# A change to a kernel

A Trainium2 kernel in raw Bass. Each change is traced through the code before it is run; then its result is given, and at the end why.

## The inputs

The reference program's inputs, by name, type and shape:

~~~text
x: float32 [64, 128, 256]
adj: float32 [64, 128, 128]
nodemask: float32 [64, 128]
L0_gnn_Wqk: float32 [256, 512]
L0_gnn_Wv: float32 [256, 256]
L0_ffn_W_gate: float32 [256, 8]
L0_ffn_b_gate: float32 [8]
L0_ffn_W_thr: float32 [256, 1]
L0_ffn_b_thr: float32 [1]
L0_ffn_W_exp: float32 [8, 256, 256]
L0_ffn_b_exp: float32 [8, 256]
L1_gnn_W1: float32 [256, 256]
L1_gnn_b1: float32 [256]
L1_gnn_W2: float32 [256, 256]
L1_gnn_b2: float32 [256]
L1_gnn_W3: float32 [256, 256]
L1_gnn_b3: float32 [256]
L1_ffn_expert_weights: float32 [2048, 2]
L1_ffn_expert_indices: int32 [2048, 2]
L1_ffn_w1: float32 [8, 256, 1024]
L1_ffn_w2: float32 [8, 1024, 256]
~~~

## The kernel

This version passes the check below. Parts that the changes do not touch are left out, as marked.

~~~python
from contextlib import ExitStack
import concourse.bass as bass
from concourse import mybir
ALU = mybir.AluOpType
ACT = mybir.ActivationFunctionType
AX = mybir.AxisListType
F32 = mybir.dt.float32
F32R = mybir.dt.float32r
I32 = mybir.dt.int32
P = 128
# ... lines 11 to 16 stand in the diff
        self.n, self.half, self.par = n, half, par
    def plus(self, k):
        total = self.par + k
        return Graph(self.n + k, self.half + total // 2, total % 2)
def wait_from(eng, sem, value):
    if not (isinstance(value, int) and value <= 0):
        eng.wait_ge(sem, value)
def pairs_of_graphs(eng, body, first, last):
    with eng.Fori(first // 2, last // 2) as half:
        for par in range(2):
            body(Graph(half * 2 + par, half, par))
def split_product(pe, out, lhs, rhs, first, last):
# ... lines 29 to 31 left out
    return pe.matmul(out, lhs_hi, rhs_hi, start=False, stop=last)
def build(nc, x, adj, nodemask, Wqk, Wv, W_gate, b_gate, W_thr, b_thr, W_exp, b_exp,
          W1, b1, W2, b2, W3, b3, moe_weights, moe_indices, moe_w1, moe_w2, out):
    B, N, D = x.shape
    A = Wqk.shape[1] // 2
    E = W_gate.shape[1]
    ME, _, F = moe_w1.shape
    T, TOP = moe_indices.shape
    KD = D // P
    KF = F // P
    TT = T // P
    SLOTS = 256
# ... lines 44 to 52 left out
    with ctx:
        def sb(name, shape, dt=F32, stack=ctx):
            return stack.enter_context(nc.sbuf_tensor(name, shape, dt))
        sems = {}
        def sem(name):
            if name not in sems:
                sems[name] = ctx.enter_context(nc.semaphore(name))
            return sems[name]
        bank = [ctx.enter_context(nc.psum_tensor(f"bank{i}", [P, 512], F32)) for i in range(8)]
# ... lines 62 to 73 left out
        gate_bias = sb("gate_bias", [P, E + 1])
        bexp = sb("bexp", [E, D])
        b12 = sb("b12", [P, 2 * KD])
# ... lines 77 to 80 left out
        p_all = sb("p_all", [P, B])
# ... lines 82 to 91 left out
        tiles_f = sb("tiles_f", [P, TILES])
        slot_f = sb("slot_f", [P, NG])
# ... lines 94 to 101 stand in the diff
        rstd = sb("rstd", [P, 1])
        statsb = sb("statsb", [P, 6])
# ... lines 104 to 109 left out
        xT_lo = [sb(f"xT_lo{i}", [P, D], F32R) for i in range(2)]
        yT_hi = sb("yT_hi", [P, D], F32R)
# ... lines 112 to 134 stand in the diff
        adjTs = [sb(f"adjTs{i}", [P, P]) for i in range(2)]
        sup = [sb(f"sup{i}", [P, D]) for i in range(3)]
        hid = [sb(f"hid{i}", [P, D]) for i in range(2)]
        hid_hi = [sb(f"hid_hi{i}", [P, D], F32R) for i in range(2)]
# ... lines 139 to 145 left out
        wrc = sb("wrc", [B, 1])
        prow = sb("prow", [B, P])
# ... lines 148 to 155 stand in the diff
        mxn = sb("mxn", [P, HALVES * D], F32, late)
        mT_hi = sb("mT_hi", [P, KD * SLOTS], F32R, late)
# ... lines 158 to 163 left out
        fy = [[sb(f"fy{i}_{k}", [P, D], F32, late) for k in range(TOP)] for i in range(2)]
        facc = [sb(f"facc{i}", [P, D], F32, late) for i in range(2)]
        fo = [sb(f"fo{i}", [P, D], F32, late) for i in range(2)]
        late.close()
        setup = ExitStack()
# ... lines 169 to 177 left out
        setup.close()
        mvh, mvl = (t[:, :].rearrange("p (k n) -> p k n", k=KD) for t in (mv_hi, mv_lo))
        gnh, gnl = (t[:, :].rearrange("p (l k n) -> p l k n", l=3, k=KD) for t in (gnn_hi, gnn_lo))
        HW = KD * F
# ... lines 182 to 191 left out
        def own_wait(eng, *waits):
            for s, v in waits:
# ... lines 194 to 209 stand in the diff
            _, mean_var, _, rs = bufs
            dve.wait_ge(sem(name + "_rstd"), n + 1)
            nc.vector.tensor_scalar(dst, src, mean_var[:, 0:1], rs[:, 0:1], ALU.subtract, ALU.mult).then_inc(
                sem(name + "_normed"), 1)
        LNA, LNB = (stats, mv, veps, rstd), (statsb, mvb, vepsb, rstdb)
        @block.sync
        def _(sp):
# ... lines 217 to 225 left out
            for l, w in enumerate((W1, W2, W3)):
# ... lines 227 to 230 left out
            sp.dma_start(gr[:, :, 0:E], W_gate.rearrange("(k p) n -> p k n", p=P)).then_inc(sem("gate_in"), 16)
            sp.dma_start(gr[:, :, E:E + 1], W_thr.rearrange("(k p) n -> p k n", p=P), allow_slow_non_contiguous=True).then_inc(sem("gate_in"), 16)
            sp.dma_start(gate_bias[:, 0:E], b_gate.partition_broadcast(P)).then_inc(sem("gate_in"), 16)
            sp.dma_start(gate_bias[:, E:E + 1], b_thr.partition_broadcast(P)).then_inc(sem("gate_in"), 16)
            sp.dma_start(bexp[:, :], b_exp).then_inc(sem("bias_in"), 16)
            sp.dma_start(b3_all[:, :], b3.partition_broadcast(P)).then_inc(sem("bias_in"), 16)
            for l, b in enumerate((b1, b2)):
                sp.dma_start(b12[:, l * KD:(l + 1) * KD], b.rearrange("(k p) -> p k", p=P), allow_slow_non_contiguous=True).then_inc(
# ... lines 239 to 247 left out
            def load1(g):
                wait_from(sp, sem("a_normed"), g.n - 1)
                sp.dma_start(xin[g.par][:, :], x[bass.ds(g.n, 1)].rearrange("o p d -> (o p) d")).then_inc(
                    sem(f"x_in{g.par}"), 16)
# ... lines 252 to 259 left out
                wait_from(sp, sem("x1_ready"), g.n - 1)
# ... lines 261 to 266 left out
            def step(g):
                load2(g.plus(2))
                store(g.plus(-2))
# ... lines 270 to 312 left out
            def load3(g):
                wait_from(sp, sem("f1"), g.n - 1)
                sp.dma_start(fx[g.par][:, :], out[bass.ds(g.n, 1)].rearrange("o p d -> (o p) d")).then_inc(
                    sem(f"fx_in{g.par}"), 16)
            def store3(g):
                sp.wait_ge(sem("f2"), g.n + 1)
                sp.dma_start(out[bass.ds(g.n, 1)].rearrange("o p d -> (o p) d"), fo[g.par][:, :]).then_inc(
# ... lines 320 to 331 left out
        def _(pool):
# ... lines 333 to 349 left out
            norm_rstd(pool, LNA, "a", 0)
            with pool.Fori(1, B) as n:
# ... lines 352 to 379 stand in the diff
                    norm_rstd(pool, LNB, "d", g.n)
            def route(c):
                own_wait(pool, (sem("scattered"), c * (16 * TOP)))
                pool.dma_start(sx[:, :], out[bass.ds(c, 1)].rearrange("o p d -> (o p) d")).then_inc(
                    sem("sx_in"), 16)
                nc.gpsimd.tensor_copy(sidx[:, :], slot_i[:, bass.ds(c * TOP, TOP)]).then_inc(sem("sidx_ready"), 1)
            def scatter(c):
                own_wait(pool, (sem("sx_in"), (c + 1) * 16), (sem("sidx_ready"), c + 1))
                for k in range(TOP):
                    nc.gpsimd.indirect_dma_start(
# ... lines 390 to 396 stand in the diff
            for par in range(2):
                pool.wait_ge(sem(f"x3_out{par}"), 16 * (TT // 2))
            pool.wait_ge(sem("slots_zeroed"), 16 * TILES * HALVES)
            def routed_pair(half):
                g = Graph(half * 2, half, 0)
                step(g)
                route(half - LEAD // 2)
                step(g.plus(1))
                scatter(half - LEAD // 2)
            routed_pair(LEAD // 2)
# ... lines 407 to 416 stand in the diff
                for h in range(HALVES):
                    norm_rstd(pool, (LNA, LNB)[h], f"m{h}", j)
            def split_h(j):
                for q in range(KF // 2):
                    pool.wait_ge(sem("h_hi"), j * (KF // 2) + (q + 1))
                    nc.gpsimd.tensor_tensor(h_lo[:, q * 512:(q + 1) * 512], hf[q % 2][:, :],
                                            h_hi[:, q * 512:(q + 1) * 512].bitcast(F32),
                                            ALU.subtract).then_inc(sem("h_split"), 1)
# ... lines 425 to 434 left out
            def gather(g):
                own_wait(pool, (sem("f2"), g.n - 1))
                nc.gpsimd.tensor_copy(sidx[:, :], slot_i[:, bass.ds(g.n * TOP, TOP)]).then_inc(
                    sem("gidx_ready"), 1)
                own_wait(pool, (sem("gidx_ready"), g.n + 1))
                for k in range(TOP):
                    nc.gpsimd.indirect_dma_start(
                        out=fy[g.par][k][:, :], out_offset=None, in_=yg[:, :],
                        in_offset=bass.IndirectOffsetOnAxis(ap=sidx[:, k:k + 1], axis=0)).then_inc(
                        sem(f"fy_in{g.par}"), 16)
                own_wait(pool, (sem(f"fy_in{g.par}"), (g.half + 1) * (16 * TOP)))
# ... lines 446 to 449 left out
        def _(act):
            def copy_const(dst, src, name):
                return nc.scalar.copy(dst, src).then_inc(sem(name), 1)
            act.wait_ge(sem("experts_in"), 16 * E)
# ... lines 454 to 462 left out
            def first(g):
                act.wait_ge(sem("a_turned"), g.n + 1)
                wait_from(act, sem("qv_done"), g.n - 1)
                nc.scalar.copy(xT_hi[g.par][:, :], bank[g.par][:, 0:D]).then_inc(sem("a_hi"), 1)
                nc.scalar.copy(adjT_all[:, bass.ds(g.n * P, P)], bank[2 + g.par][:, 0:P]).then_inc(
# ... lines 468 to 470 left out
                nc.scalar.activation(adjTm[g.par][:, :], bank[2 + g.par][:, 0:P], ACT.Copy,
                                     scale=mcol[g.par][:, 0:1]).then_inc(sem("adjTm_ready"), 1)
            def second(g):
                act.wait_ge(sem("qv_done"), g.n + 1)
                nc.scalar.copy(v_all[:, bass.ds(g.n * D, D)], bank[4 + g.par][:, D:2 * D]).then_inc(
# ... lines 476 to 478 left out
                nc.scalar.copy(agg_sb[g.par][:, :], bank[6 + g.par][:, 0:D]).then_inc(sem("agg_kept"), 1)
            def both(g):
                first(g)
                second(g.plus(-1))
# ... lines 483 to 486 left out
            act.wait_ge(sem("wneg_ready"), 1)
            nc.scalar.activation(wrow[:, :], bank[0][0:B, 0:P], ACT.Exp, bias=wneg[:, 0:1],
# ... lines 489 to 496 stand in the diff
                nc.scalar.copy(sup[l][:, :], bank[6][:, 0:D]).then_inc(sem(f"sup{l}_kept"), 1)
# ... lines 498 to 506 stand in the diff
                wait_from(act, sem("experts_done"), 4 * (g.n - 1))
                nc.scalar.copy(xT_hi[g.par][:, :], bank[0][:, 0:D]).then_inc(sem("c_hi"), 1)
            def hi_b(g):
                act.wait_ge(sem("d_turned"), g.n + 1)
                wait_from(act, sem("sup0_done"), g.n)
                nc.scalar.copy(yT_hi[:, :], bank[1][:, 0:D]).then_inc(sem("d_hi"), 1)
# ... lines 513 to 520 stand in the diff
                    hi_b(one)
                if b2:
# ... lines 523 to 530 stand in the diff
                    relu(0, one)
                if b2:
                    keep_sup(2, two)
# ... lines 534 to 548 stand in the diff
                wait_from(act, sem("layer1_done"), 4 * j)
                nc.scalar.copy(mT_hi[:, :], bank[0][:, :]).then_inc(sem("m_hi"), 1)
                act.wait_ge(sem("w1_in"), (j + 1) * 16)
                for k in range(KD):
                    nc.scalar.copy(m1h[:, k, :], wraw[:, k * F:(k + 1) * F]).then_inc(sem("w1_hi"), 1)
            def middle(j):
                wait_from(act, sem("layer2_done"), j)
                act.wait_ge(sem("w2_in"), (j + 1) * 16)
                for q in range(2):
                    nc.scalar.copy(wsplit[:, 2 * HW + q * HW // 2:2 * HW + (q + 1) * HW // 2],
# ... lines 559 to 563 left out
            def keep_y(j):
                act.wait_ge(sem("layer2_done"), j + 1)
                wait_from(act, sem("y_out"), j * 16)
                nc.scalar.copy(my[:, :], bank[1][:, :]).then_inc(sem("y_ready"), 1)
# ... lines 568 to 579 left out
        def _(dve):
# ... lines 581 to 596 left out
            def running_sum(bufs, width):
                cur, shift = 0, 1
                while shift < width:
                    dve.wait_ge(sem("routed"), count)
                    src, dst = bufs[cur], bufs[1 - cur]
# ... lines 602 to 662 left out
            dve.wait_ge(sem("mv_hi"), 1)
# ... lines 664 to 675 left out
            def low_first(g):
                dve.wait_ge(sem("a_hi"), g.n + 1)
                wait_from(dve, sem("qv_done"), g.n - 1)
                nc.vector.tensor_tensor(xT_lo[g.par][:, :], bank[g.par][:, 0:D], xT_hi[g.par][:, :].bitcast(F32),
                                        ALU.subtract).then_inc(sem("a_split"), 1)
            def dot(g):
                dve.wait_ge(sem("v_kept"), g.n + 1)
                dve.wait_ge(sem("agg_kept"), g.n + 1)
                nc.vector.tensor_tensor_reduce(out=agg_sb[g.par][:, :], in0=bank[4 + g.par][:, 0:D],
                                               in1=agg_sb[g.par][:, :], scale=1.0, scalar=0.0, op0=ALU.mult,
                                               op1=ALU.add, accum_out=wcol[g.par][:, :]).then_inc(
                    sem("w_dotted"), 1)
                dve.wait_ge(sem("w_dotted"), g.n + 1)
                nc.vector.tensor_scalar(w_all[:, bass.ds(g.n, 1)], wcol[g.par][:, :],
                                        mask_all[:, bass.ds(g.n, 1)], INV, ALU.mult, ALU.mult).then_inc(sem("w_kept"), 1)
            def both(g, ahead=2):
# ... lines 692 to 694 left out
                if ahead >= 2:
                    stats_first(g.plus(2))
                if not isinstance(g.n, int) or g.n >= 2:
                    dot(g.plus(-2))
# ... lines 699 to 709 left out
            nc.vector.tensor_reduce(wmx[:, :], bank[0][0:B, 0:P], AX.X, ALU.max).then_inc(sem("wmx_ready"), 1)
            dve.wait_ge(sem("wmx_ready"), 1)
            nc.vector.tensor_scalar(wneg[:, :], wmx[:, :], -1.0, None, ALU.mult).then_inc(sem("wneg_ready"), 1)
            dve.wait_ge(sem("wexp_ready"), 1)
            nc.vector.reciprocal(wrc[:, :], wsm[:, :]).then_inc(sem("wrc_ready"), 1)
            dve.wait_ge(sem("wrc_ready"), 1)
            nc.vector.tensor_scalar(prow[:, :], wrow[:, :], wrc[:, 0:1], None, ALU.mult).then_inc(
                sem("prow_ready"), 1)
# ... lines 718 to 728 stand in the diff
            def norm_a(g):
                wait_from(dve, sem("c_turned"), g.n)
                norm_apply(dve, x1[g.par][:, :], xn[0][:, :], LNA, "c", g.n)
            def low_a(g):
                dve.wait_ge(sem("c_hi"), g.n + 1)
                wait_from(dve, sem("experts_done"), 4 * (g.n - 1))
                nc.vector.tensor_tensor(xT_lo[g.par][:, :], bank[0][:, 0:D], xT_hi[g.par][:, :].bitcast(F32),
                                        ALU.subtract).then_inc(sem("c_split"), 1)
            def low_b(g):
                dve.wait_ge(sem("d_hi"), g.n + 1)
                wait_from(dve, sem("sup0_done"), g.n)
                nc.vector.tensor_tensor(yT_lo[:, :], bank[1][:, 0:D], yT_hi[:, :].bitcast(F32),
# ... lines 741 to 778 stand in the diff
                    sem("gw_ready"), 1)
            def combine(g, c):
# ... lines 781 to 801 stand in the diff
            def norm_b(g):
                wait_from(dve, sem("d_turned"), g.n)
                norm_apply(dve, x2[g.par][:, :], xn[1][:, :], LNB, "d", g.n)
            def finish(g):
                dve.wait_ge(sem("x3_summed"), g.n + 1)
                dve.wait_ge(sem("x2b_ready"), g.n + 1)
                wait_from(dve, sem(f"x3_out{g.par}"), g.half * 16)
                nc.vector.tensor_tensor(xo[g.par][:, :], bank[7][:, 0:D], x2b[g.par][:, :], ALU.add).then_inc(
                    sem("x3_ready"), 1)
# ... lines 811 to 835 stand in the diff
                if a:
                    norm_b(g)
# ... lines 838 to 844 stand in the diff
            gate_start(Graph(0, 0, 0))
            gate_end(Graph(0, 0, 0))
            step(Graph(0, 0, 0), b1=False, b2=False)
            step(Graph(1, 0, 1), b2=False)
            pairs_of_graphs(dve, step, 2, B - 2)
            step(Graph(B - 2, B // 2 - 1, 0))
            step(Graph(B - 1, B // 2 - 1, 1), nxt=False)
            step(Graph(B, B // 2, 0), a=False, nxt=False)
            step(Graph(B + 1, B // 2, 1), a=False, nxt=False, b1=False)
# ... lines 854 to 861 left out
            def prepare(j):
                dve.wait_ge(sem("m_hi"), j + 1)
                nc.vector.tensor_tensor(mT_lo[:, :], bank[0][:, :], mT_hi[:, :].bitcast(F32),
                                        ALU.subtract).then_inc(sem("m_split"), 1)
                for k in range(KD):
                    dve.wait_ge(sem("w1_hi"), j * 2 + (k + 1))
                    last = nc.vector.tensor_tensor(m1l[:, k, :], wraw[:, k * F:(k + 1) * F],
                                                   m1h[:, k, :].bitcast(F32), ALU.subtract)
                last.then_inc(sem("w1_split"), 1)
            def middle(j):
                for q in range(2):
                    dve.wait_ge(sem("w2_hi"), j * 2 + (q + 1))
                    lo = 3 * HW + q * HW // 2
                    last = nc.vector.tensor_tensor(wsplit[:, lo:lo + HW // 2],
                                                   wraw[:, HW + q * HW // 2:HW + (q + 1) * HW // 2],
                                                   wsplit[:, lo - HW:lo - HW // 2].bitcast(F32), ALU.subtract)
                last.then_inc(sem("w2_split"), 1)
# ... lines 879 to 896 left out
            def add(g):
# ... lines 898 to 913 left out
        def _(pe):
# ... lines 915 to 924 left out
            for c in range(2):
                for a in range(KD):
                    for k in range(KD):
                        src = qkv_raw[:, k * 2 * A + c * A + a * P:k * 2 * A + c * A + (a + 1) * P]
                        last = nc.tensor.transpose(bank[3 + c][:, a * D + k * P:a * D + (k + 1) * P], src,
# ... lines 930 to 932 left out
            for k in range(KD):
                for a in range(KD):
                    last = nc.tensor.matmul(bank[5][:, k * D:(k + 1) * D],
# ... lines 936 to 940 left out
            def turn(g):
# ... lines 942 to 946 left out
                pe.wait_ge(sem(f"adj_in{g.par}"), (g.half + 1) * 16)
                wait_from(pe, sem("adjTm_ready"), g.n - 1)
                nc.tensor.transpose(bank[2 + g.par][:, 0:P], adjin[g.par][:, :], ident[:, :]).then_inc(
                    sem("a_turned"), 1)
            def products(g):
                pe.wait_ge(sem("a_split"), g.n + 1)
                wait_from(pe, sem("w_dotted"), g.n - 1)
                for k in range(KD):
                    s = slice(k * P, (k + 1) * P)
                    last = split_product(nc.tensor, bank[4 + g.par][:, :],
                                         (xT_hi[g.par][:, s], xT_lo[g.par][:, s]), (mvh[:, k, :], mvl[:, k, :]),
                                         k == 0, k == KD - 1)
                last.then_inc(sem("qv_done"), 1)
# ... lines 960 to 963 left out
            def both(g):
                turn(g)
                products(g.plus(-1))
# ... lines 967 to 975 left out
            def turn_a(g):
                pe.wait_ge(sem("c_normed"), g.n + 1)
                wait_from(pe, sem("c_split"), g.n)
                for k in range(KD):
                    last = nc.tensor.transpose(bank[0][:, k * P:(k + 1) * P], xn[0][:, k * P:(k + 1) * P],
                                               ident[:, :])
                last.then_inc(sem("c_turned"), 1)
            def turn_b(g):
                pe.wait_ge(sem("d_normed"), g.n + 1)
                wait_from(pe, sem("d_split"), g.n)
                for k in range(KD):
                    last = nc.tensor.transpose(bank[1][:, k * P:(k + 1) * P], xn[1][:, k * P:(k + 1) * P],
                                               ident[:, :])
# ... lines 989 to 995 stand in the diff
                                         (xT_hi[g.par][:, s], xT_lo[g.par][:, s]),
                                         (gate_hi[:, w], gate_lo[:, w]), k == 0, k == KD - 1)
# ... lines 998 to 1004 stand in the diff
                                     (exh[:, k, c * 512:(c + 1) * 512], exl[:, k, c * 512:(c + 1) * 512]),
                                     k == 0, k == KD - 1)
                if k == KD - 1:
                    last.then_inc(sem("experts_done"), 1)
            def turn_gw(g):
                pe.wait_ge(sem("gw_ready"), g.n + 1)
                nc.tensor.transpose(bank[2][0:E, P:2 * P], gw[:, :], ident[:, :]).then_inc(sem("gw_turned"), 1)
            def bias(g):
                pe.wait_ge(sem("gwT_kept"), g.n + 1)
                nc.tensor.matmul(bank[2][:, D:2 * D], gwT[:, :], bexp[:, :], start=True, stop=True).then_inc(
                    sem("bexp_done"), 1)
            def support(l, g):
                pe.wait_ge(sem("d_split" if l == 0 else f"hid{l - 1}_split"), g.n + 1)
# ... lines 1018 to 1021 left out
                else:
                    nxt = g.n + 2
                    pe.wait_ge(sem("sup0_kept"), min(nxt, B) if isinstance(nxt, int) else nxt)
                hi, lo = (yT_hi, yT_lo) if l == 0 else (hid_hi[l - 1], hid_lo[l - 1])
                for k in range(KD):
                    s = slice(k * P, (k + 1) * P)
                    last = split_product(nc.tensor, bank[6][:, 0:D], (hi[:, s], lo[:, s]),
                                         (gnh[:, l, k, :], gnl[:, l, k, :]), k == 0, k == KD - 1)
                last.then_inc(sem(f"sup{l}_done"), 1)
            def aggregate(l, g):
                pe.wait_ge(sem(f"sup{l}_kept"), g.n + 1)
# ... lines 1033 to 1035 left out
                else:
                    pe.wait_ge(sem("adjTs_ready"), g.n + 1)
                    wait_from(pe, sem("hid1_ready"), g.n)
                for c in range(KD):
                    last = nc.tensor.matmul(bank[7][:, c * P:(c + 1) * P], sup[l][:, c * P:(c + 1) * P],
                                            adjTs[g.par][:, :], start=True, stop=True)
                last.then_inc(sem(f"agg{l}_done"), 1)
            def last_sum(g):
# ... lines 1044 to 1046 left out
                nc.tensor.matmul(bank[7][:, 0:D], adjTs[g.par][:, :], sup[2][:, :], start=True,
                                 stop=True).then_inc(sem("x3_summed"), 1)
# ... lines 1049 to 1055 stand in the diff
                if a:
                    experts(g, 1, 0)
                if b1:
                    turn_b(one)
                if b2:
# ... lines 1061 to 1085 stand in the diff
            turn_a(Graph(0, 0, 0))
            gate(Graph(0, 0, 0))
            step(Graph(0, 0, 0), b1=False, b2=False)
            step(Graph(1, 0, 1), b2=False)
            pairs_of_graphs(pe, step, 2, B - 2)
            step(Graph(B - 2, B // 2 - 1, 0))
            step(Graph(B - 1, B // 2 - 1, 1), nxt=False)
            step(Graph(B, B // 2, 0), a=False, nxt=False)
            step(Graph(B + 1, B // 2, 1), a=False, nxt=False, b1=False)
            phase_end(pe, 3)
            def turn_tile(j):
# ... lines 1097 to 1099 left out
                for k in range(KD):
                    for h in range(HALVES):
                        last = nc.tensor.transpose(bank[0][:, k * SLOTS + h * P:k * SLOTS + (h + 1) * P],
                                                   mxn[:, h * D + k * P:h * D + (k + 1) * P], ident[:, :])
                last.then_inc(sem("m_turned"), 1)
            def layer1(j):
                pe.wait_ge(sem("m_split"), j + 1)
                pe.wait_ge(sem("w1_split"), j + 1)
                for q in range(KF // 2):
                    wait_from(pe, sem("gelu"), (j - 1) * 4 + (q + 1))
                    for m in (2 * q, 2 * q + 1):
                        for k in range(KD):
                            f, s = slice(m * P, (m + 1) * P), slice(k * SLOTS, (k + 1) * SLOTS)
                            last = split_product(nc.tensor, bank[2 + q][:, (m % 2) * SLOTS:(m % 2 + 1) * SLOTS],
                                                 (m1h[:, k, f], m1l[:, k, f]), (mT_hi[:, s], mT_lo[:, s]),
                                                 k == 0, k == KD - 1)
                    last.then_inc(sem("layer1_done"), 1)
            def layer2(j):
                pe.wait_ge(sem("w2_split"), j + 1)
                wait_from(pe, sem("y_ready"), j)
                for h in range(HALVES):
                    for m in range(KF):
# ... lines 1122 to 1124 left out
                        last = split_product(nc.tensor, bank[1][:, h * D:(h + 1) * D], (h_hi[:, s], h_lo[:, s]),
                                             (m2h[:, m, :], m2l[:, m, :]), m == 0, m == KF - 1)
                last.then_inc(sem("layer2_done"), 1)
# ... lines 1128 to 1155 left out
~~~

## The check

Each version is built for the chip and then run in the instruction-level simulator with its race detector on. The run must end, and the outputs must be finite and agree with the reference within bounds. A version can fail by a data race, a semaphore race, a deadlock, NaN or inf, wrong values, a read of memory that it has not written, or a refusal by the build. The simulator fills memory that was never written with NaN and refuses most reads of bytes that still belong to an earlier tile.

## Change 1, to the kernel above

~~~diff
--- before.py
+++ after.py
@@ -11,6 +11,7 @@
 EPS = 1e-5
 MAX_THRESHOLD = 0.25
 ENGINES = 5
+TINY = 1e-38
 EXPERT_BANK = (3, 4, 5, 4)
 class Graph:
     def __init__(self, n, half, par):
@@ -94,8 +95,22 @@
         slot_i = sb("slot_i", [P, NG], I32)
         texp_f = sb("texp_f", [P, TILES])
         texp_i = sb("texp_i", [P, TILES], I32)
+        phase1 = ExitStack()
+        adjin = [sb(f"adjin{i}", [P, P], F32, phase1) for i in range(2)]
+        adjTm = [sb(f"adjTm{i}", [P, P], F32, phase1) for i in range(2)]
+        agg_sb = [sb(f"agg_sb{i}", [P, D], F32, phase1) for i in range(2)]
+        mv_hi = sb("mv_hi", [P, KD * 2 * D], F32R, phase1)
+        mv_lo = sb("mv_lo", [P, KD * 2 * D], F32R, phase1)
+        phase1.close()
+        x1 = [sb(f"x1_{i}", [P, D]) for i in range(2)]
+        x2 = [sb(f"x2_{i}", [P, D]) for i in range(2)]
+        x2b = [sb(f"x2b_{i}", [P, D]) for i in range(2)]
+        xo = [sb(f"xo{i}", [P, D]) for i in range(2)]
+        pv = sb("pv", [P, D])
+        odd = sb("odd", [P, D])
+        even = sb("even", [P, D])
+        bias_sb = sb("bias_sb", [P, D])
         xin = [sb(f"xin{i}", [P, D]) for i in range(2)]
-        adjin = [sb(f"adjin{i}", [P, P]) for i in range(2)]
         stats = sb("stats", [P, 6])
         mv = sb("mv", [P, 2])
         veps = sb("veps", [P, 1])
@@ -112,23 +127,15 @@
         yT_lo = sb("yT_lo", [P, D], F32R)
         mcol = [sb(f"mcol{i}", [P, 1]) for i in range(2)]
         wcol = [sb(f"wcol{i}", [P, 1]) for i in range(2)]
-        adjTm = [sb(f"adjTm{i}", [P, P]) for i in range(2)]
-        agg_sb = [sb(f"agg_sb{i}", [P, D]) for i in range(2)]
-        x1 = [sb(f"x1_{i}", [P, D]) for i in range(2)]
-        x2 = [sb(f"x2_{i}", [P, D]) for i in range(2)]
-        x2b = [sb(f"x2b_{i}", [P, D]) for i in range(2)]
-        xo = [sb(f"xo{i}", [P, D]) for i in range(2)]
-        gl = sb("gl", [P, E + 1])
-        gmx = sb("gmx", [P, 1])
-        gx = sb("gx", [P, E + 1])
-        ge = sb("ge", [P, E + 1])
-        gden = sb("gden", [P, 2])
-        grec = sb("grec", [P, 2])
+        gneg = sb("gneg", [P, E + 1])
+        gmin = sb("gmin", [P, 1])
+        ge = sb("ge", [P, E])
+        gesum = sb("gesum", [P, 1])
+        gtanh = sb("gtanh", [P, 1])
         gthr = sb("gthr", [P, 1])
         gad = sb("gad", [P, E])
         gsel = sb("gsel", [P, E])
         gsum = sb("gsum", [P, 1])
-        gsum1 = sb("gsum1", [P, 1])
         gri = sb("gri", [P, 1])
         gw = sb("gw", [P, E])
         gwT = sb("gwT", [E, P])
@@ -148,8 +155,6 @@
         early = ExitStack()
         v_all = sb("v_all", [P, B * D], F32, early)
         adjT_all = sb("adjT_all", [P, B * P], F32, early)
-        mv_hi = sb("mv_hi", [P, KD * 2 * D], F32R, early)
-        mv_lo = sb("mv_lo", [P, KD * 2 * D], F32R, early)
         early.close()
         late = ExitStack()
         mx = sb("mx", [P, HALVES * D], F32, late)
@@ -194,16 +199,17 @@
                 wait_from(eng, s, v)
             eng.sem_inc(sem("passed"), 1)
         def norm_stats(dve, src, bufs, name, n):
-            st, mean_var, veps, _ = bufs
+            st, mean_var, _, _ = bufs
             step = sem(name + "_step")
             nc.vector.bn_stats(st[:, :], src).then_inc(step, 1)
-            own_wait(dve, (step, n * 3 + 1))
+            own_wait(dve, (step, n * 2 + 1))
             nc.vector.bn_aggr(mean_var[:, :], st[:, :]).then_inc(step, 1)
-            dve.wait_ge(step, n * 3 + 2)
-            nc.vector.tensor_scalar(veps[:, :], mean_var[:, 1:2], EPS, None, ALU.add).then_inc(step, 1)
         def norm_rstd(pool, bufs, name, n):
-            _, _, veps, rs = bufs
-            pool.wait_ge(sem(name + "_step"), n * 3 + 3)
+            _, mean_var, veps, rs = bufs
+            own_wait(pool, (sem(name + "_step"), n * 2 + 2))
+            nc.gpsimd.tensor_scalar(veps[:, :], mean_var[:, 1:2], EPS, None, ALU.add).then_inc(
+                sem(name + "_veps"), 1)
+            pool.wait_ge(sem(name + "_veps"), n + 1)
             nc.gpsimd.tensor_tensor(rs[:, :], veps[:, :], minus_half[:, :], ALU.pow).then_inc(
                 sem(name + "_rstd"), 1)
         def norm_apply(dve, src, dst, bufs, name, n):
@@ -352,28 +358,30 @@
                 norm_rstd(pool, LNA, "a", n)
             phase_end(pool, 2)
             def split_hidden(l, g):
-                own_wait(pool, (sem(f"hid{l}_ready"), g.n + 1), (sem(f"sup{l + 1}_done"), g.n))
-                nc.gpsimd.tensor_copy(hid_hi[l][:, :], hid[l][:, :]).then_inc(sem(f"hid{l}_hi"), 1)
-                pool.wait_ge(sem(f"hid{l}_hi"), g.n + 1)
+                pool.wait_ge(sem(f"hid{l}_ready"), g.n + 1)
+                wait_from(pool, sem(f"sup{l + 1}_done"), g.n)
                 nc.gpsimd.tensor_tensor(hid_lo[l][:, :], hid[l][:, :], hid_hi[l][:, :].bitcast(F32),
                                         ALU.subtract).then_inc(sem(f"hid{l}_split"), 1)
-            def take_adj(g):
-                own_wait(pool, (sem("x3_summed"), g.n - 1))
-                nc.gpsimd.tensor_copy(adjTs[g.par][:, :], adjT_all[:, bass.ds(g.n * P, P)]).then_inc(
-                    sem("adjTs_ready"), 1)
+            def attend(g):
+                pool.wait_ge(sem("pv_ready"), g.n + 1)
+                pool.wait_ge(sem(f"x_in{g.par}"), (g.half + 1) * 16 + 16 * (B // 2))
+                wait_from(pool, sem("combined"), (g.n - 2) * 9 + 1)
+                nc.gpsimd.tensor_tensor(x1[g.par][:, :], pv[:, :], xin[g.par][:, :], ALU.add).then_inc(
+                    sem("x1_ready"), 1)
             def add_b3(g):
                 pool.wait_ge(sem("combined"), g.n * 9 + 9)
                 wait_from(pool, sem("x3_ready"), g.n - 1)
                 nc.gpsimd.tensor_tensor(x2b[g.par][:, :], x2[g.par][:, :], b3_all[:, :], ALU.add).then_inc(
                     sem("x2b_ready"), 1)
-            def step(g, a=True, nxt=True, b1=True, b2=True):
+            def step(g, a=True, nxt=True, nx2=True, b1=True, b2=True):
                 if b1:
-                    take_adj(g.plus(-1))
                     add_b3(g.plus(-1))
                 if nxt:
                     norm_rstd(pool, LNA, "c", g.n + 1)
                 if b2:
                     split_hidden(1, g.plus(-2))
+                if nx2:
+                    attend(g.plus(2))
                 if b1:
                     split_hidden(0, g.plus(-1))
                 if a:
@@ -390,7 +398,9 @@
                         out=xg[:, :], out_offset=bass.IndirectOffsetOnAxis(ap=sidx[:, k:k + 1], axis=0),
                         in_=sx[:, :], in_offset=None).then_inc(sem("scattered"), 16)
             LEAD = TT + 4
+            attend(Graph(0, 0, 0))
             norm_rstd(pool, LNA, "c", 0)
+            attend(Graph(1, 0, 1))
             step(Graph(0, 0, 0), b1=False, b2=False)
             step(Graph(1, 0, 1), b2=False)
             pairs_of_graphs(pool, step, 2, LEAD)
@@ -407,10 +417,10 @@
             with pool.Fori(LEAD // 2 + 1, LEAD // 2 + TT) as half:
                 routed_pair(half)
             pairs_of_graphs(pool, step, LEAD + 2 * TT, B - 2)
-            step(Graph(B - 2, B // 2 - 1, 0))
-            step(Graph(B - 1, B // 2 - 1, 1), nxt=False)
-            step(Graph(B, B // 2, 0), a=False, nxt=False)
-            step(Graph(B + 1, B // 2, 1), a=False, nxt=False, b1=False)
+            step(Graph(B - 2, B // 2 - 1, 0), nx2=False)
+            step(Graph(B - 1, B // 2 - 1, 1), nxt=False, nx2=False)
+            step(Graph(B, B // 2, 0), a=False, nxt=False, nx2=False)
+            step(Graph(B + 1, B // 2, 1), a=False, nxt=False, nx2=False, b1=False)
             pool.wait_ge(sem("scattered"), 16 * TOP * TT)
             phase_end(pool, 3)
             def rstd_rows(j):
@@ -489,8 +499,23 @@
                                  accum_out=wsm[:, :]).then_inc(sem("wexp_ready"), 1)
             phase_end(act, 2)
             def gate_exp(g):
-                act.wait_ge(sem("gx_ready"), 2 * g.n + 2)
-                nc.scalar.activation(ge[:, :], gx[:, :], ACT.Exp).then_inc(sem("ge_ready"), 1)
+                act.wait_ge(sem("gmin_ready"), g.n + 1)
+                nc.scalar.activation(ge[:, :], gneg[:, 0:E], ACT.Exp, bias=gmin[:, 0:1], scale=-1.0,
+                                     accum_out=gesum[:, :]).then_inc(sem("ge_ready"), 1)
+                nc.scalar.activation(gtanh[:, :], gneg[:, E:E + 1], ACT.Tanh, scale=-0.5).then_inc(
+                    sem("ge_ready"), 1)
+            def scale_v(g):
+                wait_from(act, sem("x1_ready"), g.n)
+                nc.scalar.activation(pv[:, :], v_all[:, bass.ds(g.n * D, D)], ACT.Copy,
+                                     scale=p_all[:, bass.ds(g.n, 1)]).then_inc(sem("pv_ready"), 1)
+            def take_adj(g):
+                wait_from(act, sem("x3_summed"), g.n - 1)
+                nc.scalar.copy(adjTs[g.par][:, :], adjT_all[:, bass.ds(g.n * P, P)]).then_inc(
+                    sem("adjTs_ready"), 1)
+            def keep_bias(g):
+                act.wait_ge(sem("bexp_done"), g.n + 1)
+                wait_from(act, sem("combined"), (g.n - 1) * 9 + 2)
+                nc.scalar.copy(bias_sb[:, :], bank[2][:, D:2 * D]).then_inc(sem("bias_kept"), 1)
             def keep_sup(l, g):
                 act.wait_ge(sem(f"sup{l}_done"), g.n + 1)
                 wait_from(act, sem("x3_summed" if l == 2 else f"agg{l}_done"), g.n)
@@ -498,9 +523,11 @@
             def relu(l, g):
                 act.wait_ge(sem(f"agg{l}_done"), g.n + 1)
                 wait_from(act, sem(f"hid{l}_split"), g.n)
-                for c in range(KD):
-                    last = nc.scalar.activation(hid[l][:, c * P:(c + 1) * P], bank[7][:, c * P:(c + 1) * P],
-                                                ACT.Relu, bias=b12[:, l * KD + c:l * KD + c + 1])
+                wait_from(act, sem(f"sup{l + 1}_done"), g.n)
+                for dst in (hid_hi[l], hid[l]):
+                    for c in range(KD):
+                        last = nc.scalar.activation(dst[:, c * P:(c + 1) * P], bank[7][:, c * P:(c + 1) * P],
+                                                    ACT.Relu, bias=b12[:, l * KD + c:l * KD + c + 1])
                 last.then_inc(sem(f"hid{l}_ready"), 1)
             def hi_a(g):
                 act.wait_ge(sem("c_turned"), g.n + 1)
@@ -513,8 +540,15 @@
             def keep_gwT(g):
                 act.wait_ge(sem("gw_turned"), g.n + 1)
                 nc.scalar.copy(gwT[:, :], bank[2][0:E, P:2 * P]).then_inc(sem("gwT_kept"), 1)
-            def step(g, a=True, nxt=True, b1=True, b2=True):
+            def step(g, a=True, nxt=True, nx2=True, b1=True, b2=True):
                 one, two = g.plus(-1), g.plus(-2)
+                if a:
+                    keep_gwT(g)
+                    keep_bias(g)
+                if b1:
+                    take_adj(one)
+                if nx2:
+                    scale_v(g.plus(2))
                 if b2:
                     keep_sup(1, two)
                 if b1:
@@ -523,8 +557,6 @@
                     relu(1, two)
                 if b1:
                     keep_sup(0, one)
-                if a:
-                    keep_gwT(g)
                 if nxt:
                     hi_a(g.plus(1))
                 if b1:
@@ -534,15 +566,18 @@
                 if nxt:
                     gate_exp(g.plus(1))
             act.wait_ge(sem("bias_in"), 64)
+            act.wait_ge(sem("p_ready"), 1)
+            scale_v(Graph(0, 0, 0))
+            scale_v(Graph(1, 0, 1))
             hi_a(Graph(0, 0, 0))
             gate_exp(Graph(0, 0, 0))
             step(Graph(0, 0, 0), b1=False, b2=False)
             step(Graph(1, 0, 1), b2=False)
             pairs_of_graphs(act, step, 2, B - 2)
-            step(Graph(B - 2, B // 2 - 1, 0))
-            step(Graph(B - 1, B // 2 - 1, 1), nxt=False)
-            step(Graph(B, B // 2, 0), a=False, nxt=False)
-            step(Graph(B + 1, B // 2, 1), a=False, nxt=False, b1=False)
+            step(Graph(B - 2, B // 2 - 1, 0), nx2=False)
+            step(Graph(B - 1, B // 2 - 1, 1), nxt=False, nx2=False)
+            step(Graph(B, B // 2, 0), a=False, nxt=False, nx2=False)
+            step(Graph(B + 1, B // 2, 1), a=False, nxt=False, nx2=False, b1=False)
             phase_end(act, 3)
             def prepare(j):
                 act.wait_ge(sem("m_turned"), j + 1)
@@ -718,11 +753,6 @@
             dve.wait_ge(sem("p_turned"), 1)
             nc.vector.tensor_copy(p_all[:, :], bank[1][:, 0:B]).then_inc(sem("p_ready"), 1)
             phase_end(dve, 2)
-            def attend(g):
-                dve.wait_ge(sem(f"x_in{g.par}"), 16 * (B // 2) + (g.half + 1) * 16)
-                nc.vector.scalar_tensor_tensor(out=x1[g.par][:, :], in0=v_all[:, bass.ds(g.n * D, D)],
-                                               scalar=p_all[:, bass.ds(g.n, 1)], in1=xin[g.par][:, :],
-                                               op0=ALU.mult, op1=ALU.add).then_inc(sem("x1_ready"), 1)
             def stats_a(g):
                 dve.wait_ge(sem("x1_ready"), g.n + 1)
                 norm_stats(dve, x1[g.par][:, :], LNA, "c", g.n)
@@ -741,38 +771,25 @@
                                         ALU.subtract).then_inc(sem("d_split"), 1)
             def gate_start(g):
                 dve.wait_ge(sem("gate_done"), g.n + 1)
-                nc.vector.tensor_tensor(gl[:, :], bank[2][:, 0:E + 1], gate_bias[:, :], ALU.add).then_inc(
+                nc.vector.scalar_tensor_tensor(out=gneg[:, :], in0=bank[2][:, 0:E + 1], scalar=-1.0,
+                                               in1=gate_bias[:, :], op0=ALU.mult, op1=ALU.subtract).then_inc(
+                    sem("gneg_ready"), 1)
+                dve.wait_ge(sem("gneg_ready"), g.n + 1)
+                nc.vector.tensor_reduce(gmin[:, :], gneg[:, 0:E], AX.X, ALU.min).then_inc(sem("gmin_ready"), 1)
+            def gate_end(g):
+                dve.wait_ge(sem("ge_ready"), 2 * g.n + 2)
+                nc.vector.tensor_scalar(gthr[:, :], gtanh[:, :], 1.0, gesum[:, 0:1], ALU.add, ALU.mult).then_inc(
                     sem("gate_step"), 1)
-                dve.wait_ge(sem("gate_step"), g.n * 11 + 1)
-                nc.vector.tensor_reduce(gmx[:, :], gl[:, 0:E], AX.X, ALU.max).then_inc(sem("gate_step"), 1)
-                nc.vector.tensor_scalar(gx[:, E:E + 1], gl[:, E:E + 1], -1.0, None, ALU.mult).then_inc(
-                    sem("gx_ready"), 1)
-                dve.wait_ge(sem("gate_step"), g.n * 11 + 2)
-                nc.vector.tensor_scalar(gx[:, 0:E], gl[:, 0:E], gmx[:, 0:1], None, ALU.subtract).then_inc(
-                    sem("gx_ready"), 1)
-            def gate_end(g):
-                dve.wait_ge(sem("ge_ready"), g.n + 1)
-                nc.vector.tensor_reduce(gden[:, 0:1], ge[:, 0:E], AX.X, ALU.add).then_inc(sem("gate_step"), 1)
-                nc.vector.tensor_scalar(gden[:, 1:2], ge[:, E:E + 1], 1.0, None, ALU.add).then_inc(
-                    sem("gate_step"), 1)
-                dve.wait_ge(sem("gate_step"), g.n * 11 + 4)
-                nc.vector.reciprocal(grec[:, :], gden[:, :]).then_inc(sem("gate_step"), 1)
-                dve.wait_ge(sem("gate_step"), g.n * 11 + 5)
-                nc.vector.tensor_scalar(gthr[:, :], grec[:, 1:2], MAX_THRESHOLD, None, ALU.mult).then_inc(
-                    sem("gate_step"), 1)
-                dve.wait_ge(sem("gate_step"), g.n * 11 + 6)
-                nc.vector.tensor_scalar(gad[:, :], ge[:, 0:E], grec[:, 0:1], gthr[:, 0:1], ALU.mult,
-                                        ALU.subtract).then_inc(sem("gate_step"), 1)
-                dve.wait_ge(sem("gate_step"), g.n * 11 + 7)
-                nc.vector.tensor_scalar(gsel[:, :], gad[:, :], 0.0, None, ALU.max).then_inc(sem("gate_step"), 1)
-                dve.wait_ge(sem("gate_step"), g.n * 11 + 8)
-                nc.vector.tensor_reduce(gsum[:, :], gsel[:, :], AX.X, ALU.add).then_inc(sem("gate_step"), 1)
-                dve.wait_ge(sem("gate_step"), g.n * 11 + 9)
-                nc.vector.scalar_tensor_tensor(out=gsum1[:, :], in0=gsum[:, :], scalar=0.0, in1=gsum[:, :],
-                                               op0=ALU.is_equal, op1=ALU.add).then_inc(sem("gate_step"), 1)
-                dve.wait_ge(sem("gate_step"), g.n * 11 + 10)
-                nc.vector.reciprocal(gri[:, :], gsum1[:, :]).then_inc(sem("gate_step"), 1)
-                dve.wait_ge(sem("gate_step"), g.n * 11 + 11)
+                dve.wait_ge(sem("gate_step"), g.n * 4 + 1)
+                nc.vector.scalar_tensor_tensor(out=gad[:, :], in0=ge[:, :], scalar=2.0 / MAX_THRESHOLD,
+                                               in1=gthr[:, 0:1].broadcast_to([P, E]), op0=ALU.mult,
+                                               op1=ALU.subtract).then_inc(sem("gate_step"), 1)
+                dve.wait_ge(sem("gate_step"), g.n * 4 + 2)
+                nc.vector.tensor_scalar(gsel[:, :], gad[:, :], 0.0, TINY, ALU.max, ALU.add,
+                                        accum_out=gsum[:, :]).then_inc(sem("gate_step"), 1)
+                dve.wait_ge(sem("gate_step"), g.n * 4 + 3)
+                nc.vector.reciprocal(gri[:, :], gsum[:, :]).then_inc(sem("gate_step"), 1)
+                dve.wait_ge(sem("gate_step"), g.n * 4 + 4)
                 wait_from(dve, sem("combined"), g.n * 9)
                 wait_from(dve, sem("gw_turned"), g.n)
                 nc.vector.tensor_scalar(gw[:, :], gsel[:, :], gri[:, 0:1], None, ALU.mult).then_inc(
@@ -781,21 +798,20 @@
                 dve.wait_ge(sem("experts_done"), g.n * 4 + (c + 1))
                 if c == 0:
                     dve.wait_ge(sem("gw_ready"), g.n + 1)
-                    wait_from(dve, sem("x2b_ready"), g.n - 1)
-                for h in range(2):
+                    dve.wait_ge(sem("bias_kept"), g.n + 1)
+                for h, (dst, start) in enumerate(((even, x1[g.par]), (odd, bias_sb))):
                     e = 2 * c + h
-                    at = e if e < 6 else e + 1
-                    if at > 0:
-                        dve.wait_ge(sem("combined"), g.n * 9 + at)
-                    src = x1 if e == 0 else x2
+                    if c > 0:
+                        dve.wait_ge(sem("combined"), g.n * 9 + (e - 1))
                     nc.vector.scalar_tensor_tensor(
-                        out=x2[g.par][:, :], in0=bank[EXPERT_BANK[c]][:, h * D:(h + 1) * D], scalar=gw[:, e:e + 1],
-                        in1=src[g.par][:, :], op0=ALU.mult, op1=ALU.add).then_inc(sem("combined"), 1)
-            def add_bias(g):
-                dve.wait_ge(sem("bexp_done"), g.n + 1)
-                dve.wait_ge(sem("combined"), g.n * 9 + 6)
-                nc.vector.tensor_tensor(x2[g.par][:, :], bank[2][:, D:2 * D], x2[g.par][:, :],
-                                        ALU.add).then_inc(sem("combined"), 1)
+                        out=dst[:, :], in0=bank[EXPERT_BANK[c]][:, h * D:(h + 1) * D], scalar=gw[:, e:e + 1],
+                        in1=(dst if c > 0 else start)[:, :], op0=ALU.mult, op1=ALU.add).then_inc(
+                        sem("combined"), 1)
+            def merge(g):
+                dve.wait_ge(sem("combined"), g.n * 9 + 8)
+                wait_from(dve, sem("x2b_ready"), g.n - 1)
+                nc.vector.tensor_tensor(x2[g.par][:, :], even[:, :], odd[:, :], ALU.add).then_inc(
+                    sem("combined"), 1)
             def stats_b(g):
                 dve.wait_ge(sem("combined"), g.n * 9 + 9)
                 norm_stats(dve, x2[g.par][:, :], LNB, "d", g.n)
@@ -811,25 +827,24 @@
             def step(g, a=True, nxt=True, b1=True, b2=True):
                 one, two, new = g.plus(-1), g.plus(-2), g.plus(1)
                 if nxt:
-                    attend(new)
                     stats_a(new)
                 if a:
                     combine(g, 0)
                 if nxt:
                     norm_a(new)
+                if a:
+                    combine(g, 1)
                 if b1:
                     low_b(one)
-                if a:
-                    combine(g, 1)
                 if nxt:
                     low_a(new)
                 if a:
                     combine(g, 2)
-                    add_bias(g)
                 if nxt:
                     gate_start(new)
                 if a:
                     combine(g, 3)
+                    merge(g)
                     stats_b(g)
                 if nxt:
                     gate_end(new)
@@ -838,7 +853,6 @@
                 if b2:
                     finish(two)
             dve.wait_ge(sem("p_ready"), 1)
-            attend(Graph(0, 0, 0))
             stats_a(Graph(0, 0, 0))
             norm_a(Graph(0, 0, 0))
             low_a(Graph(0, 0, 0))
@@ -989,7 +1003,7 @@
                 last.then_inc(sem("d_turned"), 1)
             def gate(g):
                 pe.wait_ge(sem("c_split"), g.n + 1)
-                wait_from(pe, sem("combined"), g.n * 9 - 2)
+                wait_from(pe, sem("bias_kept"), g.n)
                 for k in range(KD):
                     s, w = slice(k * P, (k + 1) * P), slice(k * NGATE, (k + 1) * NGATE)
                     last = split_product(nc.tensor, bank[2][:, 0:NGATE],
@@ -998,7 +1012,7 @@
                 last.then_inc(sem("gate_done"), 1)
             def experts(g, c, k):
                 if k == 0:
-                    behind = {0: 2 - 9, 1: 9 - 9, 2: 6 - 9, 3: 4}[c]
+                    behind = {0: 2 - 9, 1: 8 - 9, 2: 6 - 9, 3: 4}[c]
                     wait_from(pe, sem("combined"), g.n * 9 + behind)
                 s = slice(k * P, (k + 1) * P)
                 last = split_product(nc.tensor, bank[EXPERT_BANK[c]][:, :], (xT_hi[g.par][:, s], xT_lo[g.par][:, s]),
@@ -1049,7 +1063,9 @@
             def step(g, a=True, nxt=True, b1=True, b2=True):
                 one, two, new = g.plus(-1), g.plus(-2), g.plus(1)
                 if a:
+                    turn_gw(g)
                     experts(g, 0, 0)
+                    bias(g)
                     experts(g, 0, 1)
                 if b2:
                     support(1, two)
@@ -1061,25 +1077,22 @@
                     aggregate(1, two)
                 if a:
                     experts(g, 1, 1)
-                    turn_gw(g)
+                if nxt:
+                    turn_a(new)
                 if b1:
                     support(0, one)
-                if nxt:
-                    turn_a(new)
                 if a:
                     experts(g, 2, 0)
-                    bias(g)
                 if b1:
                     aggregate(0, one)
                 if a:
                     experts(g, 2, 1)
                 if b2:
                     support(2, two)
-                if a:
-                    experts(g, 3, 0)
                 if nxt:
                     gate(new)
                 if a:
+                    experts(g, 3, 0)
                     experts(g, 3, 1)
                 if b2:
                     last_sum(two)
~~~

### Trace

1. Hunks in order.
- TINY = 1e-38 is added.
- A phase1 stack holds adjin, adjTm, agg_sb, mv_hi and mv_lo. After its close, x1, x2, x2b, xo, pv, odd, even and bias_sb are allocated.
- Gate scratch is renamed (gneg, gmin, ge, gesum, gtanh). mv_hi/lo leave `early`.
- norm_stats drops to 2 step counts; veps moves to Pool with a `_veps` semaphore.
- Pool: split_hidden loses its copy, take_adj leaves, attend arrives.
- ACT: gate_exp is rewritten; scale_v, take_adj and keep_bias are added; relu writes hid_hi and hid.
- DVE: attend and add_bias leave; gate algebra is new; combine uses even/odd, then merge.
- PE: gate waits bias_kept, behind[1] = 8, and turn_gw, bias, turn_a and gate move.

2. Overlay bytes, with D = 256 and KD = 2 (a bank of 512 columns is used as D:2D). phase1: 1024 + 1024 + 2048 + 4096 + 4096 = 12288. Successors: 4 × 2048 + 4 × 1024 = 12288. The old permanent set of these pairs was also 12288, and `early` shrinks by 8192, so space does not grow. Can a phase-3 write meet a phase-2 reader? Pool writes x1 after `phase_end(pool, 2)` and ACT writes pv after `phase_end(act, 2)`. The body of phase_end is left out; its call sits on the engines between the uses, and adjTm, agg_sb and mv_hi/lo have no phase-3 use.

3. Norms. bn_stats gives n*2+1, bn_aggr n*2+2; Pool waits n*2+2, writes veps, waits `_veps` n+1, then writes rstd. Could bn_aggr(n+1) overwrite mean_var while Pool reads it? norm_apply(n) waits `_rstd` n+1, behind the veps read, and stats_a(new) comes a step after norm_a(g). For "d", norm_b(g) precedes stats_b(g+1). In the "a" phase part of `both` is left out, but norm_apply reads the same mean_var, so it must already precede the next stats.

4. attend and scale_v. pv has one slot: scale_v(n) waits x1_ready n, attend(n) waits pv_ready n+1. x1[par] of n-2 has its last reader in combine(n-2, 0), h = 0, count (n-2)*9+1, exactly attend's wait; stats and norm reads precede it on DVE. For n = 0, 1 the values -17 and -8 are skipped; n = 2 waits for 1. xin: load2 for n waits x1_ready n-1, meaning attend(n-2). Step B-3 attends B-1; the last four calls pass nx2=False on both Pool and ACT. routed_pair keeps the default, so no graph is skipped.

5. Combined counts: c = 0 gives 1, 2; then 3, 4; 5, 6; 7, 8; merge 9. For e = 2, wait 1 (even); e = 3, wait 2 (odd); e = 7, wait 6. merge waits 8 and x2b_ready n-1, so add_b3(n-2) has read x2[par]. The next writes of even/odd follow stats_b's wait for 9. e = 1 reads bias_sb after bias_kept n+1; keep_bias waits (n-1)*9+2, its previous reader.

6. Expert banks: bank 3 freed at 2; bank 4 for c = 1 needs the previous e = 6, 7, counts 7 and 8, and the constant is 8; bank 5 freed at 6; bank 4 for c = 3 freed at 4. All match.

7. Bank 2 has gate columns, gw transpose columns and bias columns. gate(new) waits bias_kept g+1, so ACT has read the bias. gate_start(new) reads after gate_done, and PE touches the bank again only at turn_gw(new), behind gw_ready. bias(g) waits gwT_kept. No two engines use the bank unordered. `start=True` of bias clears the bank's bits, as the Trainium skill's PSUM page says of first_mm, but no gate group is open then: its matmuls are contiguous in gate().

8. Does the new order deadlock in step g? PE turn_gw(g) needs gate_end(g), from step g-1, which needs gate_exp(g) and gate(g), and that needs bias_kept g, from the start of step g-1. ACT scale_v(g+2) waits attend(g+1), in Pool step g-1, whose split_hidden(1, g-3) needs relu in ACT step g-1. DVE stats_a(g+1) needs the same attend. combine(g,1) needs PE past turn_b(one) and aggregate(1,two), fed by keep_sup(1,two), none needing low_b(one). turn_a(new) needs norm_a(new), ahead of combine 1. support(0,one) needs low_b(one), whose combine 1 is already served. gate(new) needs low_a(new), before combine 2; combine 2 needs experts 2, issued before gate. gate_start(new) precedes combine 3, and gate precedes experts 3. No cycle.

9. Start: scale_v(1) waits attend(0), which needs only pv and xin; norm_rstd c 0 follows stats_a(0); hi_a(0) follows scale_v(1). It proceeds. In the tail, step B and B+1 keep take_adj(one), b2 work and finish only where flags allow.

10. relu now writes hid_hi, read by PE support(l+1), under `sup{l+1}_done` n; hid under hid_split n. ACT is strict FIFO, so the increment on the last hid write follows the hid_hi writes. relu(0,g-1) waits support(1,g-2), early in PE step g. take_adj(one) waits x3_summed one.n-1, covering last_sum(n-2). aggregate(0) waits adjTs_ready n+1.

11. Gate algebra: gneg = -logit - bias; gmin = -max; exp(-gneg + gmin) is right. tanh(logit/2)+1 = 2·sigmoid, so gthr = 2·sigmoid·sum; 8·ge - gthr is 8·sum·(prob - 0.25·sigmoid). 2.0 / 0.25 = 8, and the common factor cancels. ge_ready counts 2 per graph and gate_end waits 2n+2; gate_step runs 1 to 4 with matching waits. ge, gesum and gtanh are rewritten only after gmin_ready(new), behind gate_end(g). exp and tanh share a table set per the Trainium skill's ScalarE page.

12. TINY: `0.0, TINY, ALU.max, ALU.add, accum_out=gsum`. If every expert is below threshold, the old path gave gw = 0. If TINY is added per element, gsel = 1e-38, gsum = 8e-38 for E = 8, and gw = 1/8: a finite difference on such tokens. If it only seeds the sum, gw = 0 and the reciprocal is 1e38, finite. The Trainium skill does not say which. The case also needs a nearly flat softmax, since the maximum is at least 1/8, together with a high threshold; the reference and the values of the inputs are not printed. It remains a risk, not a shown failure. The VectorE accumulator sum itself has its wait at count 3.

13. Operands: Pool's new operands are all SBUF; each DVE instruction has at most one PSUM tensor; the narrow gate operands are F32. Semaphores grow by about six, far from likely trouble though the total is not printed.

14. Weighing: orders, counts and banks close. The riskiest new access is x1[par] written by Pool, closed by `wait_from(pool, sem("combined"), (g.n - 2) * 9 + 1)`. The residual doubt is TINY in the all-below case, which would show as wrong values. The forecast is that the version passes.

Verdict before the run: it passes the check (chance of passing: 72 in 100).

### Result

The version passed the check.

## Why change 1 passed

A near version deadlocked:

~~~text
DeadlockException: Deadlock detected!
simulate(): machine quiescent with 43 timeline(s) still parked — deadlock:
  core 0 I-1219: parked on SemWait { wait: SyncWait { sync_type: semaphore, id: 198, ant_name: Some("gw_turned"), wait_mode: sem_ge_imm, wait_value: Some(2), wait_reg: None }, receive_overhead_ns: 8 }
  core 0 I-1935: parked on SemWait { wait: SyncWait { sync_type: semaphore, id: 242, ant_name: Some("gate_step"), wait_mode: sem_ge_imm, wait_value: Some(6), wait_reg: None }, receive_overhead_ns: 7 }
[cut]
~~~

From that version to this one:

~~~diff
--- before.py
+++ after.py
@@ -781,14 +781,14 @@
                 nc.vector.tensor_scalar(gthr[:, :], gtanh[:, :], 1.0, gesum[:, 0:1], ALU.add, ALU.mult).then_inc(
                     sem("gate_step"), 1)
-                dve.wait_ge(sem("gate_step"), g.n * 5 + 1)
+                dve.wait_ge(sem("gate_step"), g.n * 4 + 1)
                 nc.vector.scalar_tensor_tensor(out=gad[:, :], in0=ge[:, :], scalar=2.0 / MAX_THRESHOLD,
                                                in1=gthr[:, 0:1].broadcast_to([P, E]), op0=ALU.mult,
                                                op1=ALU.subtract).then_inc(sem("gate_step"), 1)
-                dve.wait_ge(sem("gate_step"), g.n * 5 + 2)
+                dve.wait_ge(sem("gate_step"), g.n * 4 + 2)
                 nc.vector.tensor_scalar(gsel[:, :], gad[:, :], 0.0, TINY, ALU.max, ALU.add,
                                         accum_out=gsum[:, :]).then_inc(sem("gate_step"), 1)
-                dve.wait_ge(sem("gate_step"), g.n * 5 + 3)
+                dve.wait_ge(sem("gate_step"), g.n * 4 + 3)
                 nc.vector.reciprocal(gri[:, :], gsum[:, :]).then_inc(sem("gate_step"), 1)
-                dve.wait_ge(sem("gate_step"), g.n * 5 + 4)
+                dve.wait_ge(sem("gate_step"), g.n * 4 + 4)
                 wait_from(dve, sem("combined"), g.n * 9)
                 wait_from(dve, sem("gw_turned"), g.n)
~~~

The fragile place is the `gate_step` count in `gate_end`. Four instructions increment it for each graph: those writing `gthr`, `gad`, `gsel` and `gri`. The `gneg` and `gmin` instructions increment semaphores of their own, so the stride must be 4. `dve.wait_ge(sem("gate_step"), g.n * 4 + 1)` and its three successors keep that stride. For graph 1 they ask for 5, 6, 7 and 8, each supplied by the instruction just before the wait.

The near version differs only in the stride, `g.n * 5`. Graph 0 still asks for 1 to 4 and passes. In graph 1, reached from `step(Graph(0, 0, 0), ...)` through `gate_end(new)`, the `gthr` write raises the count to 5 while the next wait asks for 6. The only incrementers left stand behind that wait on the same engine. This is I-1935, `gate_step`, `wait_value: Some(6)`.

`gw` is then never written for graph 1, `gw_ready` never reaches 2, and PE's `turn_gw` for graph 1 cannot run. I-1219, waiting for `gw_turned` to reach 2, is likely ACT's `keep_gwT` for graph 1; the message does not name the engine. The deciding rule comes from the code: a cumulative wait's stride must equal the increments made per trip. The message confirms the value.

On a chip. No chip run of this version is shown, and a pass in the simulator leaves that open.

The trace in hindsight. The forecast was right. Step 11 decided it, with "gate_step runs 1 to 4 with matching waits": four increments per graph against a stride of 4, though the recount for graph 1 (5 to 8) was not written out. Steps 2 and 3 rested partly on left-out lines, the body of `phase_end` and part of `both`; step 13 guessed at the semaphore total. The pass settles that the build accepts the space and operands and that the simulator finds no race or deadlock. The doubt in step 12 stays open: whether `TINY` is added per element or only seeds the sum, and what follows when every expert is below the threshold. No run is shown to reach that case.

To carry over. When instructions are removed from a chain that counts on one cumulative semaphore, recount the increments per trip and compare them with the stride in every wait, testing the second trip, because in a wait of the form `g.n * 4 + 1` the first, where `g.n` is 0, passes with any stride.
